# A change to a kernel

A Trainium2 kernel in raw Bass. Each change is traced through the code before it is run; then its result is given, and at the end why.

## The inputs

The reference program's inputs, by name, type and shape:

~~~text
x: float32 [32, 64, 256]
ctx_1024: float32 [32, 1601, 256]
L0_xattn_Wq: float32 [256, 256]
L0_xattn_Wk: float32 [256, 256]
L0_xattn_Wv: float32 [256, 256]
L0_attn_Wq: float32 [256, 64]
L0_attn_Wk: float32 [256, 64]
L0_attn_Wv: float32 [256, 256]
L0_ffn_w1: float32 [1024, 256]
L0_ffn_conv_w: float32 [1024, 1, 3]
L0_ffn_conv_b: float32 [1024]
L0_ffn_w2: float32 [256, 1024]
L1_xattn_W_kv: float32 [256, 512]
L1_xattn_W_q: float32 [256, 256]
L1_xattn_W_proj: float32 [256, 256]
L1_xattn_b_proj: float32 [256]
L1_attn_Wq: float32 [16, 16, 16]
L1_attn_Wk: float32 [16, 16, 16]
L1_attn_Wv: float32 [16, 16, 16]
L1_attn_W_O: float32 [256, 256]
L1_ffn_router_w: float32 [8, 256]
L1_ffn_gate_w: float32 [8, 1024, 256]
L1_ffn_up_w: float32 [8, 1024, 256]
L1_ffn_down_w: float32 [8, 256, 1024]
~~~

## The kernel

This version passes the check below. Parts that the changes do not touch are left out, as marked.

~~~python
from contextlib import ExitStack
import concourse.bass as bass
from concourse import mybir
ALU = mybir.AluOpType
ACT = mybir.ActivationFunctionType
F32 = mybir.dt.float32
F32R = mybir.dt.float32r
I32 = mybir.dt.int32
BF16 = mybir.dt.bfloat16
AX = mybir.AxisListType.X
P = 128
B, S, D = 32, 64, 256
NK = 1601
NKP = NK + 1
TILES = B * S // P
KT = D // P
KEY_TILES = -(-NK // P)
LAST_KEYS = NK - (KEY_TILES - 1) * P
HEADS, HD = 16, 16
PAIRS = HEADS // 2
HPT = P // HD
HID = 1024
HT = HID // P
EXPERTS = 8
CHUNK = 256
CHUNKS = B * S // CHUNK
TPC = CHUNK // P
BPC = CHUNK // S
# ... lines 29 to 34 stand in the diff
SLOT_TILE = 256
SUBS = SLOT_TILE // P
SLOT_TILES = (2 * B * S - EXPERTS) // SLOT_TILE + EXPERTS
UNITS = 2 * SLOT_TILES
REGION = B * S
REGIONS = EXPERTS + 1
ROW = D + 4
RAWS = 3
TOKEN_BUFS = 3
VW = HD + 1
# ... lines 45 to 47 left out
KEY_CHUNKS = [(c, min(512, NK - c)) for c in range(0, NK, 512)]
HALF = NKP // 2 + NKP // 2 % 2
MAX_CHUNKS = [(0, 512), (512, HALF - 512), (HALF, 512), (HALF + 512, NKP - HALF - 512)]
PROJ_CHUNKS = [(0, HALF - 400), (HALF - 400, 400), (HALF, 400), (HALF + 400, NKP - HALF - 400)]
CTX_PARTS = 2
MAX_UNITS = 2 * PAIRS
K_PIECES = [("k", o, c) for o in range(KT) for c in range(len(PROJ_CHUNKS))]
V_PIECES = [("v", t, min(t + 2, KEY_TILES)) for t in range(0, KEY_TILES, 2)]
# ... lines 56 to 61 stand in the diff
EXP_P4_AT = (8, 10, 11, PLACES)
COPY_P4T_AT = (9, 11, 12, PLACES + 3)
P4T_AT = (8, 10, 12, PLACES + 2)
O4_AT = (9, 11, 13, PLACES + 3)
O4T_AT = (11, 13, PLACES + 3, PLACES + 5)
WO_AT = PLACES + 6
ROUTE_AT = (PLACES + 9, PLACES + 10)
RANKS_AT = 7
QUERY_AT = (PLACES + 6, PLACES + 7)
QUARTERS = 4
HPQ = HEADS // QUARTERS
WEIGHTS = dict(sq=64, sk=64, sv=D, cq=D, hq=P, hk=P, hv=P, router=EXPERTS)
A_WEIGHTS = ("sq", "sk", "sv")
# ... lines 75 to 85 left out
    def up(self, n=1):
        self.done += n
        return self.now()
# ... lines 89 to 97 left out
def build(nc, io, out):
    ctx = ExitStack()
    with ctx:
        def sb(name, shape, dt=F32):
            return ctx.enter_context(nc.sbuf_tensor(name, shape, dt))
        def sem(name):
            return ctx.enter_context(nc.semaphore(name))
# ... lines 105 to 112 left out
        pad_rows = sb("pad_rows", [P, SUBS, ROW])
# ... lines 114 to 121 left out
        w = {n: sb("w_" + n, [P, KT, width]) for n, width in WEIGHTS.items() if n not in A_WEIGHTS}
# ... lines 123 to 135 left out
        def scope():
            held = ExitStack()
            return held, lambda name, shape, dt=F32: held.enter_context(nc.sbuf_tensor(name, shape, dt))
# ... lines 139 to 162 left out
        ctx_raw = sb_b("ctx_raw", [P, NKP])
# ... lines 164 to 170 left out
        qbd_lo = sb_b("qbd_lo", [P, 2, KT, HPT * S], F32R)
        q_hi = sb_b("q_hi", [P, KT, P], F32R)
        q_lo = sb_b("q_lo", [P, KT, P])
        wkv_hi = sb_b("wkv_hi", [P, KT, 2 * D], F32R)
        wkv_lo = sb_b("wkv_lo", [P, KT, 2 * D], F32R)
        sideB = sb_b("sideB", [P, 3584])
        mpart = sb_b("mpart", [P, PAIRS, 2])
# ... lines 178 to 225 stand in the diff
        p_s = work[:, 0, 640:768]
        pT_s = work[:, 0, 768:896]
        x_amax, x_clip, x_inv, x_scale, x_step = (small[:, 8 + TPC * n:8 + TPC * n + TPC] for n in range(5))
        h_amax, h_clip, h_inv, h_scale, h_step = (small[:, 20 + TPC * n:20 + TPC * n + TPC] for n in range(5))
        def by_batch(m):
            return m.rearrange("p (b t) -> p b t", b=BPC)
# ... lines 232 to 240 left out
        wkv_raw = probs[:, 0, :]
# ... lines 242 to 254 left out
        logits, chances, left, hot_rank, gates, mask, acc_g, acc_m, place, region = (route[:, EXPERTS * n:EXPERTS * n + EXPERTS] for n in range(10))
# ... lines 256 to 292 left out
        XDONE_A = 2 * TILES
        XDONE_F = XDONE_A + TILES
        XDONE_B = XDONE_F + 3 * TILES
        @block.sync
        def _(sp):
# ... lines 298 to 301 left out
            sp.dma_start(ctxT[:, :, :], pair_of(io["ctxT"], 0)).then_inc(s.ctxT_in, 16)
# ... lines 303 to 305 left out
            nkeys = ctxN[:, :, :, :].rearrange("p b t n -> p b (t n)")
            sp.dma_start(nkeys, pair_of(io["ctxN"], 0)).then_inc(s.ctxN_in, 16)
            with sp.Fori(1, TILES) as i:
                sp.wait_ge(s.scores_ps, i)
# ... lines 310 to 333 stand in the diff
                      .then_inc(s.ctxB_in, 16)
            def load_tile(i):
                if i >= TOKEN_BUFS:
                    sp.wait_ge(s.xgT_ps, i - TOKEN_BUFS + 1)
                    sp.wait_ge(s.added, 16 * SUBS * (i - TOKEN_BUFS + 1))
                row = sp.value_load(row_u[0:1, i:i + 1], min_val=0, max_val=REGIONS * REGION - SLOT_TILE)
                sp.dma_start(xg[i % TOKEN_BUFS][:, :, :], slots_d[bass.ds(row, SLOT_TILE), :].rearrange("(s p) c -> p s c", p=P))\
# ... lines 341 to 347 left out
            sp.wait_ge(s.proj_ps, B * len(PIECES))
            sp.wait_ge(s.ctx_lo_ready, B * KT * CTX_PARTS)
            sp.wait_ge(s.ctx_hi_ready, B * KT * CTX_PARTS)
            for u in range(2):
                sp.dma_start(unit_raw[u][:, :], io["experts"][u]).then_inc((s.raw0_in, s.raw1_in)[u], 16)
            sp.wait_ge(s.x_spread, 16 * 2 * TILES)
            sp.dma_start(xg[0][:, :, :], slots_d[0:SLOT_TILE, :].rearrange("(s p) c -> p s c", p=P)).then_inc(s.tile0_in, 16)
# ... lines 355 to 372 left out
        def _(g):
# ... lines 374 to 413 left out
            g.iota(ids[:, :, :], pattern=[[1, TILES], [0, ROW - D]], base=0, channel_multiplier=TILES).then_inc(s.ids_ready, 1)
# ... lines 415 to 427 left out
            def ffn(at):
                for _ in chunk_at(at, 3) + chunk_at(at, 5):
                    rsqrt(mv_f, rstd_f)
            rsqrt()
            rsqrt()
            for i in range(1, TILES + 1):
                rsqrt(mv_s, rstd_s)
# ... lines 435 to 442 stand in the diff
            scp = Tally(B=2 * KEY_TILES)
            ctp = Tally(B=2 * KT * CTX_PARTS)
            kp = Tally(B=2 * len(K_PIECES))
# ... lines 446 to 449 left out
            def split_keys(n):
                for p, (_, a, chunk) in enumerate(K_PIECES):
                    c, width = PROJ_CHUNKS[chunk]
                    g.wait_ge(s.k_hi_ready, kp.up())
                    g.tensor_tensor(k_lo[:, n, a, c:c + width], k_raw[p % 2][:, 0:width], k_hi[:, n, a, c:c + width].bitcast(F32),
                                    ALU.subtract).then_inc(s.k_lo_ready, 1)
            def split_ctx(part):
                a, half = divmod(part, CTX_PARTS)
                cols = slice(half * (NKP // CTX_PARTS), (half + 1) * (NKP // CTX_PARTS))
                g.wait_ge(s.ctx_hi_ready, ctp.up())
                g.tensor_tensor(ctx_lo[:, a, cols], ctx_raw[:, cols], ctx_hi[:, a, cols].bitcast(F32), ALU.subtract).then_inc(s.ctx_lo_ready, 1)
            def spread_queries(b):
                for to, part, done in ((qbd_hi, q_hi[:, :, :].bitcast(F32), s.qbd_hi_ready), (qbd_lo, q_lo[:, :, :], s.qbd_lo_ready)):
                    g.tensor_tensor(to[:, b, :, :].rearrange("p a (h q) -> p a h q", h=HPT),
                                    part[:, :, None, b * S:b * S + S].broadcast_to([P, KT, HPT, S]),
                                    head_of[:, None, :, None].broadcast_to([P, KT, HPT, S]), ALU.mult).then_inc(done, 1)
# ... lines 466 to 482 left out
            def pool_pair(first, last, ranked):
# ... lines 484 to 504 left out
                if not last:
# ... lines 506 to 509 left out
                    split_ctx(2)
                    split_ctx(3)
                if not first:
                    rsqrt()
                    xnp.up()
                if not last:
                    split_queries()
# ... lines 517 to 532 stand in the diff
                enter("B", i, 2)
                for t in bt:
                    t.enter("B", i, 2)
# ... lines 536 to 547 left out
            def add_tile(i):
                g.wait_ge(s.eo_ready, (i + 1) * SUBS)
                if i == 0:
                    g.wait_ge(s.sum_in, 16)
                else:
                    g.wait_ge(s.added, 16 * SUBS * i)
# ... lines 554 to 559 left out
        def _(act):
# ... lines 561 to 573 left out
            def copy_xnT(at=0):
                act.wait_ge(s.xn_ps, T["xn_ps"].up())
                act.copy(xnT[:, :, :].rearrange("p k t -> p (k t)"), bank(at, 256)).then_inc(s.xnT_ready, 1)
            act.wait_ge(s.consts_ready, NCONST)
            act.wait_ge(s.fold_ps, 1)
            act.copy(fold[:, :, :].rearrange("p k n -> p (k n)"), bank(0)).then_inc(s.fold_ready, 1)
            act.wait_ge(s.fold_ps, 2)
# ... lines 581 to 590 stand in the diff
                act.copy(v_s, bank(2, 256)).then_inc(s.qkv_ready, 1)
            def exp_s():
                act.wait_ge(s.snmax_ready, T["snmax"].up())
                act.activation(p_s, s_s, ACT.Exp, bias=small[:, 5:6], scale=1 / 8,
                               accum_out=small[:, 6:7]).then_inc(s.sp_ready, 1)
            def copy_pT_s():
                act.wait_ge(s.spT_ps, T["spT"].up())
                act.copy(pT_s, bank(2, P, at=384)).then_inc(s.spT_ready, 1)
            def centre_taps(q):
                f, m = divmod(q, GROUPS)
# ... lines 601 to 607 stand in the diff
                    for f in chunk_at(step, 9 + m):
                        centre_taps(GROUPS * f + m)
                for f in chunk_at(step, 8):
                    act.wait_ge(s.xf_ps, f + 1)
                    act.copy(xsT_hi[:, :, :].rearrange("p k t -> p (k t)"), bank(3)).then_inc(s.xf_hi_ready, 1)
                for f in chunk_at(step, 17):
                    act.wait_ge(s.rows_ps, f + 1)
# ... lines 615 to 621 stand in the diff
            def act_pair_a(i):
                first, last = i == 0, i == TILES - 1
                if not first:
                    copy_xsT()
                act.wait_ge(s.nmax_ready, T["nmax"].up())
                act.activation(probsA, PS[:, 2048:2048 + NK], ACT.Exp, bias=small[:, 1:2], scale=1 / 16,
# ... lines 628 to 630 left out
                act.wait_ge(s.pT_ps, 4 * i + 2)
                act.copy(probsAT[:, 4:8, :].rearrange("p t q -> p (t q)"), bank(6)).then_inc(s.pTa_ready, 1)
                act.wait_ge(s.pT_ps, 4 * i + 4)
                act.copy(probsAT[0:LAST_KEYS, 12, :], bank(0, P, slice(0, LAST_KEYS))).then_inc(s.pTa_ready, 1)
# ... lines 635 to 639 left out
                if not first:
                    copy_pT_s()
# ... lines 642 to 644 left out
                act.copy(attT[:, :, :].rearrange("p k t -> p (k t)"), bank(5, 256)).then_inc(s.attT_ready, 1)
                ffn(2 * i + 1)
            copy_xnT()
# ... lines 648 to 660 stand in the diff
                pieces_evac[0] += 1
                kind, a, b = piece
                if kind == "k":
                    c, width = PROJ_CHUNKS[b]
# ... lines 665 to 667 left out
                    act.copy(k_raw[p % 2][:, 0:width], bank(at, width)).then_inc(s.k_raw_ready, 1)
                    act.copy(k_hi[:, n, a, c:c + width], bank(at, width)).then_inc(s.k_hi_ready, 1)
                elif b - a == 2:
                    act.copy(vals_of(n, slice(a, b))[:, :, :, 0:HD], bank(at).rearrange("p (t h d) -> p t h d", h=HEADS, d=HD)).then_inc(s.v_ready, 1)
                else:
                    act.copy(vals_of(n, a)[0:LAST_KEYS, :, 0:HD], bank(at, D, slice(0, LAST_KEYS)).rearrange("p (h d) -> p h d", d=HD)).then_inc(s.v_ready, 1)
            def round_ctx(part):
                a, half = divmod(part, CTX_PARTS)
                cols = slice(half * (NKP // CTX_PARTS), (half + 1) * (NKP // CTX_PARTS))
                if half == 0:
                    act.wait_ge(s.ctxB_in, T["ctx"].up(16))
                act.copy(ctx_hi[:, a, cols], ctx_raw[:, cols]).then_inc(s.ctx_hi_ready, 1)
            pieces_evac = [0]
            def exp_p4(q):
                act.wait_ge(s.s4_centred, T["s4"].up())
                act.activation(s4[q % 2], s4[q % 2], ACT.Exp, scale=HD ** -0.5).then_inc(s.p4_ready, 1)
# ... lines 684 to 703 left out
            def prepare(tile):
                if tile == PLACES + 7:
                    copy_xnT(7)
                    act.wait_ge(s.qbd_lo_ready, T["qbd"].up())
                    T["qbd"].up()
                    query()
            def query():
                act.wait_ge(s.qB_ps, T["qB"].up())
                act.mul(qT.rearrange("p k t -> p (k t)"), bank(7, 256), HD ** -0.5).then_inc(s.qB_ready, 1)
                act.wait_ge(s.qB_ready, T["qmul"].up())
                act.copy(q_hi[:, :, :].rearrange("p k t -> p (k t)"), qT.rearrange("p k t -> p (k t)")).then_inc(s.q_hi_ready, 1)
            def copy_sums():
                act.wait_ge(s.pv_done, T["pv"].up())
                act.copy(sums_sb[:, :], bank(4, D)).then_inc(s.sums_ready, 1)
            def act_pair(first, last):
                for b in range(2):
# ... lines 720 to 728 left out
                    for t in range(KEY_TILES):
# ... lines 730 to 733 left out
                        act.activation(probs[rows, t % PROBS, :], PS[rows, 1024 * (t % 2):1024 * (t % 2) + 1024],
                                       ACT.Exp).then_inc(s.pr_ready, 1)
                        if not first:
                            finish(b * PLACES + t)
                        if not last:
                            if t % 2:
# ... lines 740 to 755 stand in the diff
                round_ctx(part)
            act_pair(True, False)
            with act.Fori(1, TILES - 1) as i:
# ... lines 759 to 763 left out
            def round_wide(u):
# ... lines 765 to 767 left out
                act.copy(unit_hi[u % 2][:, 0:UP_GATE], unit_raw[u % RAWS][:, 0:UP_GATE]).then_inc(s.wide_hi, 1)
            def round_down(u):
                if u >= 2:
                    act.wait_ge(s.down_ps, u - 1)
                act.copy(unit_hi[u % 2][:, UP_GATE:UW], unit_raw[u % RAWS][:, UP_GATE:UW]).then_inc(s.down_hi, 1)
            def round_x(i):
# ... lines 774 to 776 left out
                act.copy(xT_hi[i % 2][:, :, :].rearrange("p k t -> p (k t)"), bank(6)).then_inc(s.xg_hi_ready, 1)
# ... lines 778 to 807 left out
        def _(pe):
# ... lines 809 to 850 left out
            def project_s():
                pe.wait_ge(s.xsT_ready, T["xsT"].up())
# ... lines 853 to 864 left out
            def weigh_s():
                pe.wait_ge(s.spT_ready, T["spT"].up())
                pe.matmul(bank(2, D), pT_s, v_s, start=True, stop=True).then_inc(s.so_ps, 1)
                T["x_done"].up()
            def added(f):
# ... lines 870 to 884 stand in the diff
                    for f in chunk_at(step, 9 + m):
                        hidden_group(GROUPS * f + m)
                for f in chunk_at(step, 8):
                    pe.wait_ge(s.xf_ready, TPC * (f + 1))
                    if f >= 2:
                        pe.wait_ge(s.diag_ready, TPC * (f - 1))
                    for a in range(KT):
                        for k in range(TPC):
                            mm = pe.transpose(bank(3, P, at=a * CHUNK + k * P), xf[k][:, a * P:a * P + P], ident[:, :])
                    mm.then_inc(s.xf_ps, 1)
                for f in chunk_at(step, 15):
                    pe.wait_ge(s.hmax_ready, TPC * (f + 1))
                    if f:
                        pe.wait_ge(s.x_done, added(f - 1))
                    for k in range(TPC):
                        mm = pe.transpose(bank(3, P, at=k * P), hmax[:, k * P:k * P + P], ident[:, :])
                    mm.then_inc(s.hmaxT_ps, 1)
                for f in chunk_at(step, 17):
                    pe.wait_ge(s.diag_ready, TPC * (f + 1))
                    for k in range(TPC):
                        mm = pe.matmul(bank(3, P, at=k * P), ones[:, :], diag[:, k, :], start=True, stop=True)
                    mm.then_inc(s.rows_ps, 1)
                for f in chunk_at(step, 18):
                    pe.wait_ge(s.hq_ready, f + 1)
                    for k in range(TPC):
                        for j in range(HT):
                            mm = pe.matmul(bank(3, D, at=k * D), hq[:, j, k * P:k * P + P], w2q[:, j, :], start=j == 0, stop=j == HT - 1)
                    mm.then_inc(s.o_ps, 1)
                    T["x_done"].up(TPC)
# ... lines 914 to 977 left out
            project_s()
            ffn(2 * TILES)
            pe.wait_ge(s.qkv_ready, T["qkv"].up(2))
# ... lines 981 to 988 stand in the diff
                at = 6 - count[0] % 2
                count[0] += 1
                p = count[0] - 1
                if p >= 2 and p - 2 < len(K_PIECES):
                    pe.wait_ge(s.k_hi_ready, T["k_sb"].now() + p - 1)
                elif p >= 2:
                    pe.wait_ge(s.v_ready, T["v_sb"].now() + p - 1 - len(K_PIECES))
                if kind == "k":
                    c, width = PROJ_CHUNKS[b]
                    cols = slice(a * P, a * P + P)
# ... lines 999 to 1022 left out
            def weigh(n, t):
                rows = slice(0, keys_of(t))
                pe.wait_ge(s.pr_ready, T["pr"].up())
                for g in range(4):
                    for j in range(4):
                        h = 4 * g + j
                        mine = (t * HEADS + h) * VW
# ... lines 1030 to 1041 left out
            def finish(place, ranked, queries):
# ... lines 1043 to 1073 left out
                if place in S4_AT:
# ... lines 1075 to 1082 left out
                    for r in range(2):
                        part = slice(64 * r, 64 * r + 64)
# ... lines 1085 to 1097 left out
                if place in O4_AT:
# ... lines 1099 to 1105 left out
                    for k in range(HPQ):
                        mine = head_in(q, k) * HD
# ... lines 1108 to 1126 left out
            def prepare(place):
                if place == QUERY_AT[0]:
                    transpose_xn(7)
                if place == QUERY_AT[1]:
                    pe.wait_ge(s.xnT_ready, T["xnT"].up())
                    for o in range(KT):
                        for k in range(KT):
                            mm = pe.matmul(bank(7, P, at=o * P), w["cq"][:, k, o * P:o * P + P], xnT[:, k, :], start=k == 0, stop=k == KT - 1)
                    mm.then_inc(s.qB_ps, 1)
                    T["qB_sb"].up()
            def pe_batch(n, first, last, ranked):
# ... lines 1138 to 1188 left out
                for t in range(0, KEY_TILES, 2):
                    for one in range(t, min(t + 2, KEY_TILES)):
                        scores(one)
                    beside(n * PLACES + t)
                    if t:
                        weigh(n, t - 2)
                        weigh(n, t - 1)
                    beside(n * PLACES + t + 1)
# ... lines 1197 to 1209 stand in the diff
            pe_pair(True, False, False)
            for i in range(1, TILES - 1):
                pe_pair(False, False, i >= 2)
            pe_pair(False, True, True)
            weigh(1, KEY_TILES - 1)
            end_batch(1)
            for place in range(ROUTE_AT[1] + 1):
# ... lines 1217 to 1232 left out
            def up_and_gate(u):
# ... lines 1234 to 1239 left out
                for pair in range(2):
# ... lines 1241 to 1243 left out
                    for at, hi, lo, done in ((m % 2, gate_hi, gate_lo, s.g_ps), (2 + m % 2, up_hi, up_lo, s.u_ps)):
                        for j in range(2):
                            to = bank(at, SLOT_TILE, at=j * SLOT_TILE)
                            for k in range(KT):
                                cols = slice((2 * pair + j) * P, (2 * pair + j) * P + P)
# ... lines 1249 to 1252 left out
            def down(u):
# ... lines 1254 to 1258 left out
                for n in range(SUBS):
                    if not half and i:
                        pe.wait_ge(s.eo_ready, (i - 1) * SUBS + n + 1)
                    cols = slice(n * P, n * P + P)
# ... lines 1263 to 1276 left out
        def _(v):
# ... lines 1278 to 1295 left out
            def moments(xi, stat=stat, mv=mv):
                v.bn_stats(stat[:, :], xi).then_inc(s.vec_step, 1)
                v.wait_ge(s.vec_step, own())
                v.tensor_copy(carrier_v[:, :], eps[:, :])
                v.bn_aggr(mv[:, :], stat[:, :]).then_inc(s.ln_var, 1)
            def normalize(xi, xn=xn[:, :], mv=mv, rstd=rstd):
                v.wait_ge(s.ln_rstd, T["rstd"].up())
                return v.tensor_scalar(xn, xi, mv[:, 0:1], rstd[:, 1:2], ALU.subtract, ALU.mult)
            v.wait_ge(s.first_in, FIRST_IN)
            v.wait_ge(s.consts_ready, NCONST)
            layer_norm(x[:, 0, :]).then_inc(s.xn_ready, 1)
            for n, r in enumerate((w1_raw, w2_raw)):
                v.tensor_reduce(small[:, 86 + n:87 + n], r, AX, ALU.add, apply_absolute_value=True).then_inc(s.vec_step, 1)
# ... lines 1309 to 1311 left out
            v.tensor_scalar(small[:, 80:82], bank(2, 2), 1.0 / (HID * D), 1e-5, ALU.mult, ALU.max).then_inc(s.vec_step, 1)
# ... lines 1313 to 1316 left out
            for n, (r, q) in enumerate(((w1_raw, w1q), (w2_raw, w2q))):
                v.tensor_scalar(r, r, small[:, 82 + n:83 + n], MAGIC, ALU.mult, ALU.add).then_inc(s.vec_step, 1)
                v.wait_ge(s.vec_step, own())
                v.tensor_scalar(r, r, MAGIC, 1.0, ALU.subtract, ALU.min).then_inc(s.vec_step, 1)
                v.wait_ge(s.vec_step, own())
                v.tensor_scalar(q[:, :, :].rearrange("p a n -> p (a n)"), r, -1.0, None, ALU.max).then_inc(s.vec_step, 1)
                v.wait_ge(s.vec_step, own())
            def norm_s(xi):
# ... lines 1325 to 1331 stand in the diff
                v.wait_ge(s.vec_step, own())
                v.tensor_reduce(small[:, 4:5], s_s, AX, ALU.max).then_inc(s.vec_step, 1)
                v.wait_ge(s.vec_step, own())
                v.tensor_scalar(small[:, 5:6], small[:, 4:5], -1 / 8, None, ALU.mult).then_inc(s.snmax_ready, 1)
            def add_s(xi):
# ... lines 1337 to 1339 left out
                v.wait_ge(s.so_ps, T["so"].up())
                v.scalar_tensor_tensor(xi, bank(2, D), small[:, 7:8], xi, ALU.mult, ALU.add).then_inc(s.x_done, 1)
# ... lines 1342 to 1346 left out
            def moments_f(t):
                v.wait_ge(s.x_done, T["x_done"].now())
# ... lines 1349 to 1351 left out
            def quantise_x(t):
# ... lines 1353 to 1366 left out
                v.tensor_scalar(xf[k][:, :], xf[k][:, :], MAGIC, x_step[:, one], ALU.subtract, ALU.mult).then_inc(s.xf_ready, 1)
            def rest_of_xf(f):
                v.wait_ge(s.xf_hi_ready, f + 1)
                v.tensor_tensor(xsT_lo[:, :, :].rearrange("p k t -> p (k t)"), bank(3),
                                xsT_hi[:, :, :].bitcast(F32).rearrange("p k t -> p (k t)"), ALU.subtract).then_inc(s.xf_lo_ready, 1)
            def side_taps(q):
                f, m = divmod(q, GROUPS)
# ... lines 1374 to 1391 stand in the diff
                stepped(v.tensor_reduce(h_amax, bank(3, CHUNK).rearrange("p (k t) -> p k t", k=TPC), AX, ALU.max))
                stepped(v.tensor_scalar(h_clip, h_amax, 1e-5, None, ALU.max))
                v.reciprocal(h_inv, h_clip).then_inc(s.vec_step, 1)
                both = T["step"].up(2)
                v.tensor_scalar(h_step, h_clip, small[:, 85:86], None, ALU.mult).then_inc(s.vec_step, 1)
                v.wait_ge(s.vec_step, both)
                stepped(v.tensor_scalar(h_scale, h_inv, 127.0, None, ALU.mult))
# ... lines 1399 to 1405 stand in the diff
            def add_ffn(f):
                v.wait_ge(s.o_ps, f + 1)
                for k in range(TPC):
                    xk = x[:, TPC * f + k, :]
                    v.scalar_tensor_tensor(xk, bank(3, D, at=k * D), h_step[:, k:k + 1], xk, ALU.mult, ALU.add).then_inc(s.x_done, 1)
                T["x_done"].up(TPC)
            def ffn(step):
                for f in chunk_at(step, 8):
                    rest_of_xf(f)
                for m in range(GROUPS):
                    for f in chunk_at(step, 9 + m):
                        side_taps(GROUPS * f + m)
                for f in chunk_at(step, 17):
                    scale_hidden(f)
                for f in chunk_at(step, 18):
                    add_ffn(f)
                for f in chunk_at(step, 15):
                    hidden_steps(f)
                for k in range(TPC):
                    for f in chunk_at(step, 3 + 2 * k):
                        moments_f(TPC * f + k)
                    for f in chunk_at(step, 13 + k):
                        hidden_max(f, k)
                for k in range(TPC):
                    for f in chunk_at(step, 4 + 2 * k):
                        quantise_x(TPC * f + k)
            def vec_pair_a(i):
                first, xi = i == 0, x[:, i, :]
# ... lines 1434 to 1442 left out
                for q in (0, 2):
                    v.wait_ge(s.pT_ps, 4 * i + q + 1)
                    v.tensor_copy(probsAT[:, 4 * q:4 * q + 4, :].rearrange("p t q -> p (t q)"), bank(5 + q)).then_inc(s.pT_ready, 1)
# ... lines 1446 to 1448 left out
                v.wait_ge(s.probsA_ready, T["probsA"].up())
                v.reciprocal(small[:, 3:4], small[:, 2:3]).then_inc(s.vec_step, 1)
                v.wait_ge(s.vec_step, own())
                v.wait_ge(s.av_ps, T["av"].up())
# ... lines 1453 to 1456 left out
                v.tensor_tensor(xi, bank(7, D), xi, ALU.add).then_inc(s.x_done, 1)
                T["x_done"].up()
# ... lines 1459 to 1461 left out
                vec_pair_a(i)
            norm_s(x[:, TILES - 1, :])
            ffn(2 * TILES - 1)
# ... lines 1465 to 1471 stand in the diff
                return x[:, bass.ds(i, 1), :].rearrange("p a n -> p (a n)")
            def end_batch(b):
                v.wait_ge(s.den_ps, T["den"].up())
                mine = attn4[:, :, b * S:b * S + S]
                v.reciprocal(mine, bank(7, D).rearrange("p (g q) -> p g q", g=4)).then_inc(s.vec_step, 1)
                v.wait_ge(s.vec_step, own())
                v.tensor_tensor(mine, sums_sb[:, :].rearrange("p (g q) -> p g q", g=4), mine, ALU.mult).then_inc(s.attn_ready, 1)
            def maxima(b, first):
                for u in range(MAX_UNITS):
                    pair, half = divmod(u, 2)
                    width = HALF if half == 0 else NK - HALF
                    at = 1024 * ((u + 1) % 2)
                    v.wait_ge(s.mx_ps, T["mx"].up())
                    v.tensor_reduce(mpart[:, pair, half:half + 1], PS[:, at:at + width], AX, ALU.max).then_inc(s.mx_red, 1)
# ... lines 1486 to 1488 left out
                v.tensor_reduce(m8[:, :, 0:PAIRS], mpart[:, None, :, :].broadcast_to([P, 4, PAIRS, 2]), AX, ALU.max).then_inc(s.m8_ready, 1)
# ... lines 1490 to 1559 left out
            def finish(window, xi, numbers, ranked, spread):
# ... lines 1561 to 1609 left out
                if window == PLACES + 8:
# ... lines 1611 to 1613 left out
                    normalize(xi, xrow[:, 0:D]).then_inc(s.xn_ready, 1)
                if window == PLACES + 10:
                    v.wait_ge(s.logits_ps, T["logits"].up())
                    v.tensor_reduce(logit_max, bank(7, EXPERTS), AX, ALU.max).then_inc(s.vec_step, 1)
                    v.wait_ge(s.vec_step, own())
                    v.tensor_scalar(logits, bank(7, EXPERTS), logit_max, None, ALU.subtract).then_inc(s.rexp_in, 1)
            def prepare(window, xi):
                if window == PLACES + 4:
                    moments(xi)
                    normalize(xi).then_inc(s.xn_ready, 1)
            def vec_pair(before, after, numbers, ranked):
                spread = T["spread"].up(32) if ranked else None
                for b in range(2):
                    maxima(b, before is None)
                    for t in range(0, KEY_TILES, 2):
                        if before is not None:
                            finish(b * PLACES + t, before, numbers, ranked, spread)
                        if after is not None:
# ... lines 1632 to 1641 stand in the diff
            v.wait_ge(s.vec_step, own())
            vec_pair(None, x[:, 1, :], None, False)
            vec_pair(x[:, 0, :], x[:, 2, :], ids[:, 0, :], False)
            with v.Fori(2, TILES - 1) as i:
# ... lines 1646 to 1649 left out
            def rest_of_wide(u):
                v.wait_ge(s.wide_hi, u + 1)
                v.tensor_tensor(unit_lo[u % 2][:, 0:UP_GATE], unit_raw[u % RAWS][:, 0:UP_GATE],
                                unit_hi[u % 2][:, 0:UP_GATE].bitcast(F32), ALU.subtract).then_inc(s.wide_lo, 1)
# ... lines 1654 to 1740 left out
def kernel(**inputs):
# ... lines 1742 to 1755 left out
    ctxT = np.zeros((B, P, KT, NKP), ctx.dtype)
    ctxT[:, :, :, :NK] = ctx.transpose(0, 2, 1).reshape(B, KT, P, NK).transpose(0, 2, 1, 3)
    ctxN = np.zeros((B, KEY_TILES * P, D), ctx.dtype)
    ctxN[:, :NK] = ctx
    ctxN = ctxN.reshape(B, KEY_TILES, P, D).transpose(0, 2, 1, 3)
    def unit(e, half):
        mine = slice(half * HID // 2, (half + 1) * HID // 2)
# ... lines 1763 to 1781 left out
    fed, io = {}, {}
    for name, m in arrays.items():
        fed[f"in_{name}"] = np.ascontiguousarray(m)
        io[name] = nc.dram_tensor(f"in_{name}", m.shape, mb.dt.from_np(m.dtype), kind="ExternalInput").ap()
# ... lines 1786 to 1789 left out
~~~

## The check

Each version is built for the chip and then run in the instruction-level simulator with its race detector on. The run must end, and the outputs must be finite and agree with the reference within bounds. A version can fail by a data race, a semaphore race, a deadlock, NaN or inf, wrong values, a read of memory that it has not written, or a refusal by the build. The simulator fills memory that was never written with NaN and refuses most reads of bytes that still belong to an earlier tile.

## Change 1, to the kernel above

~~~diff
--- before.py
+++ after.py
@@ -29,6 +29,7 @@
 HID_BUFS = 3
 GROUPS = HT // 2
 FFN_STEPS = 4 * CHUNKS + 15
+TAIL_GROUP = GROUPS * (CHUNKS - 2)
 UJ = HT // 2
 UW = 2 * KT * UJ * P + UJ * D
 UP_GATE = 2 * KT * UJ * P
@@ -56,6 +57,7 @@
 PIECES = K_PIECES + V_PIECES
 PIECE_AFTER = (0, 2, 3, 4, 5, 7, 9, 10, 12, 13, 15)
 CTX_AT = {0: (0,), 2: (1,), 8: (2,), 10: (3,)}, {0: (0,), 2: (1,), 6: (2, 3)}
+BESIDE_FFN = list(range(2 * TILES + 4, FFN_STEPS)) + [None] * (len(PIECES) - FFN_STEPS + 2 * TILES + 4)
 PROBS = 4
 PLACES = KEY_TILES + 1
 S4_AT = (6, 8, 10, 12)
@@ -178,48 +180,72 @@
         sh8 = sb_b("sh8", [P, 2, P], BF16)
         sums_sb = sb_b("sums", [P, D])
         phase_b.close()
-        ctxT = sb("ctxT", [P, 2, KT * NKP])
-        ctxN = sb("ctxN", [P, 2, KEY_TILES, D])
-        work = sb("work", [P, 2, KT * NKP])
-        hidden_f = sb("hidden_f", [P, HID_BUFS, HT, CHUNK])
-        hq = sb("hq", [P, HT, CHUNK], BF16)
-        xsT_hi = sb("xsT_hi", [P, KT, CHUNK], F32R)
-        xsT_lo = sb("xsT_lo", [P, KT, CHUNK], F32R)
-        xf = [sb(f"xf{n}", [P, D]) for n in range(TPC)]
-        diag = sb("diag", [P, TPC, P])
-        rowscale = sb("rowscale", [P, CHUNK])
-        hmax = sb("hmax", [P, CHUNK])
-        reload = sb("reload", [P, 1])
-        attn_ch = sb("attn_ch", [P, KT, P])
-        big = sb("big", [P, 4096])
-        w_a = {n: sb("w_" + n, [P, KT, width]) for n, width in WEIGHTS.items() if n in A_WEIGHTS}
+        def whole(size):
+            return -(-size // 32) * 32
+        row_b = NKP * 4
+        vals_at = whole(row_b) + 2 * whole(2 * row_b)
+        k_hi_at = vals_at + 8 * (KEY_TILES * HEADS * VW + HD)
+        k_lo_at = k_hi_at + 4 * row_b
+        probs_at = k_lo_at + 4 * row_b
+        qbd_hi_at = probs_at + 4 * PROBS * HEADS * S
+        qbd_lo_at = qbd_hi_at + 8 * KT * HPT * S
+        side_at = qbd_lo_at + 8 * KT * HPT * S + 8 * KT * P + 16 * KT * D
+        filled = [0]
+        def put(name, shape, dt=F32, at=None):
+            if at is not None and at > filled[0]:
+                sb(f"gap_{name}", [P, (at - filled[0]) // 4])
+                filled[0] = at
+            size = 2 if dt is BF16 else 4
+            for n in shape[1:]:
+                size *= n
+            filled[0] += whole(size)
+            return sb(name, shape, dt)
+        ctxT = put("ctxT", [P, 2, KT * NKP])
+        ctxN = put("ctxN", [P, 2, KEY_TILES, D])
+        work = put("work", [P, 2, KT * HID])
+        hidden_f = [put("hidden_f0", [P, HT, CHUNK], at=k_hi_at + 2 * row_b)]
+        xsT_hi = put("xsT_hi", [P, KT, CHUNK], F32R)
+        xsT_lo = put("xsT_lo", [P, KT, CHUNK], F32R)
+        probsAT = put("probsAT", [P, KEY_TILES, P], at=k_lo_at)
+        qkT = put("qkT", [P, KT, P])
+        xs = put("xs", [P, D])
+        xsT = put("xsT", [P, KT, P])
+        attn_ch = put("attn_ch", [P, KT, P])
+        fold = put("fold", [P, KT, D])
+        hidden_f.append(put("hidden_f1", [P, HT, CHUNK], at=k_lo_at + 2 * row_b))
+        hq = put("hq", [P, HT, CHUNK], BF16)
+        probs_A = put("probs_A", [P, NKP], at=probs_at)
+        hidden_f.append(put("hidden_f2", [P, HT, CHUNK], at=probs_at + 8 * HEADS * S))
+        vout = put("vout", [P, KT, D])
+        xf = [put(f"xf{n}", [P, D], at=None if n else qbd_hi_at + 4 * KT * HPT * S) for n in range(TPC)]
+        diag = put("diag", [P, TPC, P])
+        rowscale = put("rowscale", [P, CHUNK])
+        w_a = {n: put("w_" + n, [P, KT, width]) for n, width in WEIGHTS.items() if n in A_WEIGHTS}
         w.update(w_a)
-        fold = sb("fold", [P, KT, D])
-        vout = sb("vout", [P, KT, D])
-        convw = sb("convw", [P, HT, 3])
-        convb = sb("convb", [P, HT])
-        w1q = sb("w1q", [P, KT, HID], F32R)
-        w2q = sb("w2q", [P, HT, D], BF16)
-        stat_s = sb("stat_s", [P, 6])
-        mv_s = sb("mv_s", [P, 2])
-        rstd_s = sb("rstd_s", [P, 2])
-        stat_f = sb("stat_f", [P, 6])
-        mv_f = sb("mv_f", [P, 2])
-        rstd_f = sb("rstd_f", [P, 2])
+        w2q = put("w2q", [P, HT, D], BF16, at=qbd_lo_at + 4 * KT * HPT * S)
+        w1q = put("w1q", [P, KT, HID], F32R, at=side_at + 4 * KT * P)
+        hmax = put("hmax", [P, CHUNK])
+        reload = put("reload", [P, 1])
+        convw = put("convw", [P, HT, 3])
+        convb = put("convb", [P, HT])
+        stat_s = put("stat_s", [P, 6])
+        mv_s = put("mv_s", [P, 2])
+        rstd_s = put("rstd_s", [P, 2])
+        stat_f = put("stat_f", [P, 6])
+        mv_f = put("mv_f", [P, 2])
+        rstd_f = put("rstd_f", [P, 2])
         PS = ctx.enter_context(nc.psum_tensor("PS", [P, 8 * 512], F32))
         slots_d = nc.dram_tensor("slots_d", (REGIONS * REGION, ROW), F32).ap()
         sum_d = nc.dram_tensor("sum_d", (B * S + SLOT_TILE, D), F32).ap()
         def bank(n, width=512, rows=slice(0, P), at=0):
             return PS[rows, 512 * n + at:512 * n + at + width]
+        def hidden_bank(q):
+            return 4 if q > TAIL_GROUP and q % 2 else 1
         ctxTv = ctxT[:, :, :].rearrange("p b (k n) -> p b k n", k=KT)
         ctxNf = ctxN[:, :, :, :].rearrange("p b t n -> p (b t n)")
-        probsA = big[:, 0:NK]
-        probsAT = big[:, 1664:1664 + KEY_TILES * P].rearrange("p (t q) -> p t q", q=P)
-        qkT = big[:, 3328:3584].rearrange("p (k t) -> p k t", k=KT)
+        probsA = probs_A[:, 0:NK]
         att = cat[:, :]
         attT = attn_ch
-        xs = big[:, 3584:3840]
-        xsT = big[:, 3840:4096].rearrange("p (k t) -> p k t", k=KT)
         qk_s = work[0:64, 0, 0:256]
         v_s = work[:, 0, 256:512]
         s_s = work[:, 0, 512:640]
@@ -310,24 +336,34 @@
                 sp.dma_start(ctxT[:, :, :], pair_of(io["ctxT"], i)).then_inc(s.ctxT_in, 16)
                 sp.wait_ge(s.av_ps, i)
                 sp.dma_start(nkeys, pair_of(io["ctxN"], i)).then_inc(s.ctxN_in, 16)
+            def load_ctx(n, a):
+                sp.wait_ge(s.ctx_lo_ready, (KT * n + a) * CTX_PARTS)
+                sp.dma_start(ctx_raw[:, :], io["ctxT"][n, :, a * NKP:(a + 1) * NKP]).then_inc(s.ctxB_in, 16)
+            slots_by_sub = slots_d.rearrange("(r i s p) c -> s r p i c", r=REGIONS, s=SUBS, p=P)
+            def pad_regions(regions):
+                for r in regions:
+                    for k in range(SUBS):
+                        sp.dma_start(slots_by_sub[k, r], pad_rows[:, k, None, :].broadcast_to([P, REGION // SLOT_TILE, ROW])).then_inc(s.pads_in, 16)
             sp.wait_ge(s.scores_ps, TILES)
+            sp.dma_start(ctx_raw[:, :], io["ctxT"][0, :, 0:NKP]).then_inc(s.ctxB_in, 16)
+            sp.wait_ge(s.pT_ps, 4 * TILES)
+            sp.dma_start(wkv_raw, io["w_kv"]).then_inc(s.wkv_in, 16)
+            load_ctx(0, 1)
             sp.wait_ge(s.cp_zero, 6)
             for h in range(HEADS):
                 g, j = divmod(h, 4)
                 sp.dma_start(w_cp4[32 * j:32 * j + HD, g, :], io["w_cp"][h % HPT * HD:h % HPT * HD + HD, h // HPT, :]).then_inc(s.cp_in, 16)
             sp.dma_start(w_cp4[HD:HD + 1, 0, :], io["b_p"][0:1, :]).then_inc(s.cp_in, 16)
             sp.wait_ge(s.ids_ready, 4)
-            for k in range(SUBS):
-                sp.dma_start(slots_d.rearrange("(i s p) c -> s p i c", s=SUBS, p=P)[k],
-                             pad_rows[:, k, None, :].broadcast_to([P, REGIONS * REGION // SLOT_TILE, ROW])).then_inc(s.pads_in, 16)
-            for a in range(KT):
-                if a:
-                    sp.wait_ge(s.ctx_lo_ready, a * CTX_PARTS)
-                sp.dma_start(ctx_raw[:, :], io["ctxT"][0, :, a * NKP:(a + 1) * NKP]).then_inc(s.ctxB_in, 16)
-                if not a:
-                    sp.wait_ge(s.x_done, XDONE_F)
-                    sp.dma_start(wkv_raw, io["w_kv"]).then_inc(s.wkv_in, 16)
-            with sp.Fori(1, B) as n:
+            pad_regions(range(0, 3))
+            load_ctx(1, 0)
+            pad_regions(range(3, 5))
+            load_ctx(1, 1)
+            pad_regions(range(5, 7))
+            load_ctx(2, 0)
+            pad_regions(range(7, 9))
+            load_ctx(2, 1)
+            with sp.Fori(3, B) as n:
                 for a in range(KT):
                     sp.wait_ge(s.ctx_lo_ready, n * (KT * CTX_PARTS) + a * CTX_PARTS)
                     sp.dma_start(ctx_raw[:, :], io["ctxT"][bass.ds(n, 1), :, a * NKP:(a + 1) * NKP].rearrange("b p n -> (b p) n"))\
@@ -435,8 +471,6 @@
                 ffn(2 * i - 1)
                 if i < TILES - 1:
                     rsqrt()
-            for at in range(2 * TILES + 1, FFN_STEPS):
-                ffn(at)
             qb = Tally(B=1)
             sqk = Tally(B=3)
             s4p = Tally(B=QUARTERS)
@@ -517,16 +551,23 @@
                     g.wait_ge(s.sc_ps, scp.now() + KEY_TILES)
                     spread_queries(0)
                 scp.up(2 * KEY_TILES)
+            split_ctx(0)
+            split_ctx(1)
+            for at in range(2 * TILES + 1, FFN_STEPS):
+                ffn(at)
             rsqrt()
+            g.wait_ge(s.av_ps, TILES)
+            split_ctx(2)
+            split_ctx(3)
+            g.wait_ge(s.so_ps, TILES)
             g.memset(vals[:, :, :], 1.0).then_inc(s.ones_ready, 1)
             split_queries()
             spread_queries(0)
-            for part in range(KT * CTX_PARTS):
-                split_ctx(part)
             split_keys(0)
             for part in range(KT * CTX_PARTS):
                 split_ctx(part)
-            g.wait_ge(s.pads_in, 16 * SUBS)
+            g.wait_ge(s.pads_in, 16 * SUBS * REGIONS)
+            g.wait_ge(s.x_done, XDONE_F)
             pool_pair(True, False, False)
             pool_pair(False, False, False)
             with g.Fori(2, TILES - 1) as i:
@@ -581,10 +622,10 @@
             act.copy(vout[:, :, :].rearrange("p k n -> p (k n)"), bank(1)).then_inc(s.fold_ready, 1)
             def copy_qkT():
                 act.wait_ge(s.qk_ps, T["qk_ps"].up())
-                act.copy(qkT.rearrange("p k t -> p (k t)"), bank(0, 256, at=256)).then_inc(s.qk_ready, 1)
+                act.copy(qkT[:, :, :].rearrange("p k t -> p (k t)"), bank(0, 256, at=256)).then_inc(s.qk_ready, 1)
             def copy_xsT():
                 act.wait_ge(s.xs_ps, T["xs_ps"].up())
-                act.copy(xsT.rearrange("p k t -> p (k t)"), bank(0, 256)).then_inc(s.xsT_ready, 1)
+                act.copy(xsT[:, :, :].rearrange("p k t -> p (k t)"), bank(0, 256)).then_inc(s.xsT_ready, 1)
             def copy_qkv():
                 act.wait_ge(s.qkv_ps, T["qkv"].up())
                 act.copy(qk_s, bank(0, 256, slice(0, 64), 256)).then_inc(s.qkv_ready, 1)
@@ -601,7 +642,7 @@
                 act.wait_ge(s.h_ps, q + 1)
                 for n in range(2):
                     j = 2 * m + n
-                    act.activation(hidden_f[:, f % HID_BUFS, j, :], bank(1, CHUNK, at=n * CHUNK), ACT.Identity,
+                    act.activation(hidden_f[f % HID_BUFS][:, j, :], bank(hidden_bank(q), CHUNK, at=n * CHUNK), ACT.Identity,
                                    bias=convb[:, j:j + 1], scale=convw[:, j, 1:2]).then_inc(s.h_mid, 1)
             def ffn(step):
                 for m in range(GROUPS):
@@ -615,7 +656,7 @@
                     act.copy(rowscale[:, :], bank(3, CHUNK)).then_inc(s.rows_ready, 1)
                 for f in chunk_at(step, 13):
                     act.wait_ge(s.taps_done, HT * (f + 1))
-                    mine = hidden_f[:, f % HID_BUFS, :, :].rearrange("p j t -> p (j t)")
+                    mine = hidden_f[f % HID_BUFS][:, :, :].rearrange("p j t -> p (j t)")
                     act.activation(mine, mine, ACT.Silu).then_inc(s.silu_done, 1)
                     if step < 2 * TILES:
                         act.activation(reload[:, :], eps[:, :], ACT.Exp)
@@ -648,13 +689,6 @@
             copy_qkT()
             for i in range(TILES):
                 act_pair_a(i)
-            copy_xsT()
-            copy_qkv()
-            ffn(2 * TILES)
-            exp_s()
-            copy_pT_s()
-            for step in range(2 * TILES + 1, FFN_STEPS):
-                ffn(step)
             def evac(piece, n):
                 act.wait_ge(s.proj_ps, T["proj"].up())
                 at = 6 - pieces_evac[0] % 2
@@ -740,16 +774,28 @@
                                 for part in CTX_AT[b].get(t - 1, ()):
                                     round_ctx(part)
                             prepare(b * PLACES + t)
+            round_ctx(0)
+            round_ctx(1)
+            copy_xsT()
+            copy_qkv()
+            ffn(2 * TILES)
+            exp_s()
+            copy_pT_s()
+            ffn(2 * TILES + 1)
+            act.wait_ge(s.wkv_in, 16)
+            act.copy(wkv_hi[:, :, :].rearrange("p k n -> p (k n)"), wkv_raw).then_inc(s.wkv_hi_ready, 1)
+            ffn(2 * TILES + 2)
+            round_ctx(2)
+            round_ctx(3)
+            copy_xnT(7)
+            ffn(2 * TILES + 3)
+            query()
             T["qbd"].up()
             act.wait_ge(s.ones_ready, 1)
-            act.wait_ge(s.wkv_in, 16)
-            act.copy(wkv_hi[:, :, :].rearrange("p k n -> p (k n)"), wkv_raw).then_inc(s.wkv_hi_ready, 1)
-            copy_xnT(7)
-            query()
-            for part in range(KT * CTX_PARTS):
-                round_ctx(part)
             pieces_evac[0] = 0
-            for piece in PIECES:
+            for piece, step in zip(PIECES, BESIDE_FFN):
+                if step is not None:
+                    ffn(step)
                 evac(piece, 0)
             T["k_lo"].up(len(K_PIECES))
             for part in range(KT * CTX_PARTS):
@@ -870,15 +916,17 @@
                 return min(2 * (2 * f + 8) + 1, 2 * TILES) + TPC * (f + 1)
             def hidden_group(q):
                 f, m = divmod(q, GROUPS)
-                if q:
+                if 0 < q <= TAIL_GROUP:
                     pe.wait_ge(s.taps_done, 2 * q)
+                elif q > TAIL_GROUP + 1:
+                    pe.wait_ge(s.taps_done, 2 * (q - 1))
                 if m == 0:
                     pe.wait_ge(s.xf_lo_ready, f + 1)
                 for n in range(2):
                     cols = slice((2 * m + n) * P, (2 * m + n) * P + P)
                     for a in range(KT):
-                        pe.matmul(bank(1, CHUNK, at=n * CHUNK), w1q[:, a, cols], xsT_hi[:, a, :], start=a == 0, stop=False)
-                        mm = pe.matmul(bank(1, CHUNK, at=n * CHUNK), w1q[:, a, cols], xsT_lo[:, a, :], start=False, stop=a == KT - 1)
+                        pe.matmul(bank(hidden_bank(q), CHUNK, at=n * CHUNK), w1q[:, a, cols], xsT_hi[:, a, :], start=a == 0, stop=False)
+                        mm = pe.matmul(bank(hidden_bank(q), CHUNK, at=n * CHUNK), w1q[:, a, cols], xsT_lo[:, a, :], start=False, stop=a == KT - 1)
                 mm.then_inc(s.h_ps, 1)
             def ffn(step):
                 for m in range(GROUPS):
@@ -981,8 +1029,8 @@
             scores_s()
             transpose_p_s()
             weigh_s()
-            for step in range(2 * TILES + 1, FFN_STEPS):
-                ffn(step)
+            ffn(2 * TILES + 1)
+            ffn(2 * TILES + 2)
             count = [0]
             def project(piece, n):
                 kind, a, b = piece
@@ -1197,13 +1245,16 @@
             def pe_pair(first, last, ranked):
                 for n in range(2):
                     pe_batch(n, first, last, ranked)
-            pe.wait_ge(s.x_done, XDONE_F)
-            for place in QUERY_AT:
-                prepare(place)
+            prepare(QUERY_AT[0])
+            ffn(2 * TILES + 3)
+            prepare(QUERY_AT[1])
             count[0] = 0
-            pe.wait_ge(s.wkv_lo_ready, 1)
-            pe.wait_ge(s.ctx_lo_ready, T["ctxB"].up(KT * CTX_PARTS))
-            for piece in PIECES:
+            for piece, step in zip(PIECES, BESIDE_FFN):
+                if step is not None:
+                    ffn(step)
+                if piece == PIECES[0]:
+                    pe.wait_ge(s.wkv_lo_ready, 1)
+                    pe.wait_ge(s.ctx_lo_ready, T["ctxB"].up(KT * CTX_PARTS))
                 project(piece, 0)
             T["k_sb"].up(len(K_PIECES))
             T["v_sb"].up(len(V_PIECES))
@@ -1325,7 +1376,7 @@
                 v.wait_ge(s.x_done, T["x_done"].now())
                 v.tensor_copy(carrier_v[:, :], eps[:, :])
                 moments(xi, stat_s, mv_s)
-                normalize(xi, xs, mv_s, rstd_s).then_inc(s.xs_ready, 1)
+                normalize(xi, xs[:, :], mv_s, rstd_s).then_inc(s.xs_ready, 1)
             def mask_s():
                 v.wait_ge(s.ss_ps, T["ss"].up())
                 v.tensor_tensor(s_s, bank(2, P, at=256), causal[:, :], ALU.add).then_inc(s.vec_step, 1)
@@ -1374,18 +1425,18 @@
                 v.wait_ge(s.h_mid, 2 * (q + 1))
                 for n in range(2):
                     j = 2 * m + n
-                    acc, h = by_batch(hidden_f[:, f % HID_BUFS, j, :]), by_batch(bank(1, CHUNK, at=n * CHUNK))
+                    acc, h = by_batch(hidden_f[f % HID_BUFS][:, j, :]), by_batch(bank(hidden_bank(q), CHUNK, at=n * CHUNK))
                     v.scalar_tensor_tensor(acc[:, :, 1:S], h[:, :, 0:S - 1], convw[:, j, 0:1], acc[:, :, 1:S], ALU.mult, ALU.add)\
                      .then_inc(s.vec_step, 1)
                 v.wait_ge(s.vec_step, T["step"].up(2))
                 for n in range(2):
                     j = 2 * m + n
-                    acc, h = by_batch(hidden_f[:, f % HID_BUFS, j, :]), by_batch(bank(1, CHUNK, at=n * CHUNK))
+                    acc, h = by_batch(hidden_f[f % HID_BUFS][:, j, :]), by_batch(bank(hidden_bank(q), CHUNK, at=n * CHUNK))
                     v.scalar_tensor_tensor(acc[:, :, 0:S - 1], h[:, :, 1:S], convw[:, j, 2:3], acc[:, :, 0:S - 1], ALU.mult, ALU.add)\
                      .then_inc(s.taps_done, 1)
             def hidden_max(f, k):
                 v.wait_ge(s.silu_done, f + 1)
-                v.tensor_reduce(hmax[:, k * P:k * P + P], hidden_f[:, f % HID_BUFS, :, k * P:k * P + P].rearrange("p j t -> p t j"), AX, ALU.max,
+                v.tensor_reduce(hmax[:, k * P:k * P + P], hidden_f[f % HID_BUFS][:, :, k * P:k * P + P].rearrange("p j t -> p t j"), AX, ALU.max,
                                 apply_absolute_value=True).then_inc(s.hmax_ready, 1)
             def hidden_steps(f):
                 v.wait_ge(s.hmaxT_ps, f + 1)
@@ -1399,7 +1450,7 @@
                 for k in range(TPC):
                     v.tensor_scalar(diag[:, k, :], ident[:, :], h_scale[:, k:k + 1], None, ALU.mult).then_inc(s.diag_ready, 1)
             def scale_hidden(f):
-                mine = hidden_f[:, f % HID_BUFS, :, :]
+                mine = hidden_f[f % HID_BUFS][:, :, :]
                 v.wait_ge(s.rows_ready, f + 1)
                 stepped(v.tensor_tensor(mine, mine, rowscale[:, None, :].broadcast_to([P, HT, CHUNK]), ALU.mult))
                 v.tensor_scalar(hq[:, :, :], mine, MAGIC, MAGIC, ALU.add, ALU.subtract).then_inc(s.hq_ready, 1)
@@ -1465,7 +1516,14 @@
             mask_s()
             ffn(2 * TILES)
             add_s(x[:, TILES - 1, :])
-            for step in range(2 * TILES + 1, FFN_STEPS):
+            ffn(2 * TILES + 1)
+            moments(x[:, 0, :])
+            normalize(x[:, 0, :]).then_inc(s.xn_ready, 1)
+            ffn(2 * TILES + 2)
+            v.wait_ge(s.wkv_hi_ready, 1)
+            v.tensor_tensor(wkv_lo[:, :, :].rearrange("p k n -> p (k n)"), wkv_raw,
+                            wkv_hi[:, :, :].bitcast(F32).rearrange("p k n -> p (k n)"), ALU.subtract).then_inc(s.wkv_lo_ready, 1)
+            for step in range(2 * TILES + 3, FFN_STEPS):
                 ffn(step)
             v.wait_ge(s.x_done, XDONE_F)
             def tile_of_x(i):
@@ -1632,10 +1690,6 @@
                             prepare(b * PLACES + t, after)
             def numbers_of(i):
                 return ids[:, bass.ds(i, 1), :].rearrange("p a n -> p (a n)")
-            prepare(PLACES + 4, x[:, 0, :])
-            v.wait_ge(s.wkv_hi_ready, 1)
-            v.tensor_tensor(wkv_lo[:, :, :].rearrange("p k n -> p (k n)"), wkv_raw,
-                            wkv_hi[:, :, :].bitcast(F32).rearrange("p k n -> p (k n)"), ALU.subtract).then_inc(s.wkv_lo_ready, 1)
             v.wait_ge(s.ids_ready, 6)
             v.memset(route[:, 6 * EXPERTS:8 * EXPERTS], 0.0)
             v.tensor_scalar(region, rank[:, :], -float(REGION), float(REGION * EXPERTS), ALU.mult, ALU.add).then_inc(s.vec_step, 1)
~~~

### Trace

1. Hunks in order.
 - Constants: TAIL_GROUP = 4·6 = 24; BESIDE_FFN.
 - Layout: phase A buffers go through `put`, placed under phase B's; `hidden_f` becomes three tensors; `hidden_bank` alternates banks 1 and 4.
 - SP: earlier loads of ctx_raw and wkv_raw; pads in 18 DMAs on pads_in; Fori from 3.
 - Pool: `split_ctx` and `spread_queries(0)` no longer sit behind the whole feed-forward tail; pads_in wait 16·2·9.
 - ACT: rounding, query and wkv_hi sit among ffn steps 32 to 35; the other steps sit beside the pieces.
 - PE: tail waits; steps beside the pieces.
 - Vector: norm of x[:, 0] and wkv_lo move forward.

2. Counts. TILES = 16, CHUNKS = 8, FFN_STEPS = 47. `range(36, 47)` has 11 entries. PIECES has 2·4 + 7 = 15, and 15 − 47 + 32 + 4 = 4 Nones. The zip covers 15, and steps 33 to 46 each occur once on ACT, PE and Vector. pads_in: 2 subs · 9 regions = 18 DMAs, matching 288.

3. Does the bank pair race? Group q runs at step q + 9. q = 24 uses bank 1 and waits 48. q = 25 takes bank 4 with no wait. Bank 4 was last read by Vector's scaling into `att` for tile 15, and the PE waits `att_ready` for it before its attT transposes. Every reuse of a bank waits for the group two back. Closed. Projections use banks 6 and 5, and the query uses 7.

4. ctx loads. n = 0: a = 0 after scores_ps 16, a = 1 after ctx_lo_ready 2; then `load_ctx(1, 0)` waits 4, (1, 1) 6, (2, 0) 8, (2, 1) 10, and Fori at n = 3 waits 12. The sequence is continuous.

5. Does `split_ctx(1)` hit ctxN before the last AV product? Bytes per partition from the common base: row_b = 6408. ctx_raw takes 6432 and ctx_hi 12832, so ctx_lo starts at 19264, and its a = 0 row ends at 25672. ctxT ends at 25632, so 40 bytes fall in ctxN. The split waits `ctx_hi_ready`, which ACT raises only after act_pair_a(15), whose attT copy follows the AV product. Ordered.

6. wkv_raw lies on probs_A, and its DMA waits `s.pT_ps, 4 * TILES`, after every transpose read it. Closed. The norm of x[:, 0] follows moments_f at step 33. Whether its rstd count matches depends on lines 1349 to 1366, left out. Pool's order (`ffn(33)`, then `rsqrt()`) agrees with Vector's.

7. Does the new layout keep live tail buffers off what phase B writes early? Intended addresses: vals_at = 32096, k_hi_at = 60512, k_lo_at = 86144, probs_at = 111776, qbd_hi_at = 128160, qbd_lo_at = 136352, q_hi at 144544. hidden_f0 is put at 60512 + 12816 = 73328, which is 16 mod 32. The gap is 73328 − 68640 = 4688 bytes, not a multiple of 32. The code's own `whole` rounds each tensor to 32, but `filled[0] = at` does not round the gap.

8. With rounding to 32, the drift is counted. gap_hidden_f0: 4688 becomes 4704 (+16). After xsT_lo, filled = 85616 and gap_probsAT = 528 becomes 544 (+16). After fold, filled = 98944, and gap_hidden_f1 = 98960 − 98944 = 16 becomes 32 (+16). After hq, filled = 111248 and gap_probs_A = 528 becomes 544 (+16). The total is 64 bytes, and no later gap takes it back, since gaps are sized from `filled`. Aligning starts instead of padding sizes gives the same 64.

9. Consequences: hidden_f2, meant to end at 128160, ends at 128224, 64 bytes into batch 0 of qbd_hi. rowscale ends at 136416, 64 bytes into qbd_lo. w2q ends at 144608, 64 bytes into q_hi.

10. Could a builder that does not round save it? Then phase B shrinks: vals starts at 6408 + 25632 = 32040, 56 bytes below vals_at, so qbd_hi starts at 128104 while hidden_f2 ends at 128160. Alignment to 16 leaves 48 bytes. The overlap remains with each; the missing declarations at 164 to 170 are taken as ctx_hi, ctx_lo, vals, k_hi, k_lo, probs, qbd_hi, as the new offset formulas list them.

11. Is the overlap live? hidden_f2 holds chunk 5; Vector's `scale_hidden(5)` rewrites it at step 37, after `rows_ready` from ACT's step 37. `spread_queries(0)` on Pool needs q_hi, ready after ACT's step 35, so_ps and the query split; nothing makes it wait for hq_ready or for that Vector step. Vector's step 37 waits nothing of qbd_hi. Pool's write to qbd_hi and Vector's read and write of the last 64 bytes of hidden_f2 (j = 7, tokens 240 to 255) are unordered. The Trainium skill's overview says engines run in parallel and are ordered only by semaphores.

12. The same holds for rowscale: ACT copies it at steps 37, 41 and 45, while Pool writes qbd_lo batch 0. For w2q, ACT writes q_hi in `query()` before the PE reads w2q at steps 38, 42 and 46 through rows_ready and hq_ready, so that pair is ordered but the weights are spoiled. On a chip that would be wrong values; in the simulator it would likely be a refused read, met after the race.

13. Other early targets: k_hi batch 0 (60512 to 73328) covers only work; k_lo batch 0 covers probsAT to fold, dead after step 32; vals waits so_ps 16. Those close. The aliasing of k_raw and qT against w1q rests on lines left out.

14. Forecast: the bank alternation and counts look sound. The layout's unrounded gaps put hidden_f2 and rowscale over the query blocks that Pool fills during the tail, so a data race is expected first, with spoiled w2q values behind it. The remaining doubt is the allocator's rounding.

Verdict before the run: it fails with a data race (chance of passing: 36 in 100).

### Result

The version failed with a data race.

~~~text
RaceCondition: Single-core race (core 0)
WRITE(rowscale) without proper synchronization with prior op WRITE(qbd_lo) which is Pool instruction #146, but this WRITE is only synchronized with Pool instructions through #143.
Prior Instruction I-1343 :  PL TensorTensor out=[dt.float32r@qbd_lo_set:[[2048, 128], [1, 1024]]] in=[dt.float32@q_lo_set:[[256, 128], [128, 2], [0, 8], [1, 64]], dt.float32@head_of_set:[[8, 128], [0, 2], [1, 8], [0, 64]]] op=AluOpType.mult  update:S[qbd_lo_ready]++1
Current Instruction I-2425 : ACT TensorCopy wait:S[rows_ps]>=6 out=[dt.float32@rowscale_set:[[256, 128], [1, 256]]] in=[dt.float32@PS_set+1536:[[4096, 128], [1, 256]]]  update:S[rows_ready]++1
~~~

## Trying a fix

Steps 8, 9 and 12 found this: rowscale ends at 136416, 64 bytes into qbd_lo batch 0. Pool's I-1343 fills that block while ACT's I-2425 copies rowscale after rows_ps 6. The repair must count each gap in `put` at its rounded size.

~~~diff
--- before.py
+++ after.py
@@ -195,5 +195,5 @@
             if at is not None and at > filled[0]:
                 sb(f"gap_{name}", [P, (at - filled[0]) // 4])
-                filled[0] = at
+                filled[0] += whole(at - filled[0])
             size = 2 if dt is BF16 else 4
             for n in shape[1:]:
~~~

hidden_f0 and hidden_f1 begin 16 bytes late, at 73344 and 98976, but the next gaps shrink to 512 bytes and absorb that. hidden_f2 then ends at 128160, rowscale at 136352 and w2q at 144544, exactly where qbd_hi, qbd_lo and q_hi begin. No space is added. The remaining risk is another race hidden by the first, chiefly k_raw or qT against w1q and its followers, whose slices are left out. Chance of passing: 77 in 100.

The patched version passed the check.

The pass confirms that counting each gap at its rounded size cures the overlap; the patched version was not run on a chip. It adds no wait and gives up no part of the change. The forecast's doubt about `k_raw` and `qT` against `w1q` guessed at left-out slices, and the simulator's race detector reported nothing there. The layout of `sideB` and the spoiled w2q were not tested alone.

## Why change 1 failed

Two buffers that different engines use need either disjoint addresses or a semaphore order between those uses. Before the change, the PE waited for `XDONE_F` ahead of the query and ACT ran its whole feed-forward tail first; the change dropped that order and relied on addresses alone. A chip would be harmed as well: the Trainium skill's overview says the engines run in parallel, ordered only through semaphores. The rest comes from the code's arithmetic.

The trace in hindsight. The forecast was right. Steps 7 to 9 decided it, and step 12 named the reported pair. Step 10 has wrong numbers: without rounding "hidden_f2 ends at 128160" should be 128136, since probs_A then takes 6408 bytes, not 6432. Aligned to 16 it ends at 128144 against qbd_hi at 128112, so "leaves 48 bytes" should be 32. Its conclusion of an overlap survives. The hidden_f2 and qbd_hi pair of step 11 is likely but was not reported; its Vector access waits for the `rows_ready` that ACT's blamed copy raises. Step 12 says too much of rowscale at steps 41 and 45. `k_raw` has two slots, so ACT's evacuation of piece 2, before step 41, must wait for Pool's split of piece 0, which follows the fill of qbd_lo. Those two copies are then ordered after the fill and would overwrite it rather than race with it; the wait itself would stand in lines 665 to 667, left out. The spoiled w2q of step 12 was not shown by a run either. The patched version has neither overlap. Steps 5, 6 and 10 rested on left-out lines, and the allocator's rounding was assumed; the pass of the patched version supports it.

To carry over. When a change places buffers by hand with filler tensors, check that the running total counts each filler at the size the allocator gives it, and add up any drift up to each exact-fit neighbour whose bytes are in use at the same time.
